# A change to a kernel

A Trainium2 kernel in raw Bass. Each change is traced through the code before it is run; then its result is given, and at the end why.

## The inputs

From the reference program:

~~~python
kernel_name = 'mk_perceiver_d1_seqx_r4_0eb1a5'
~~~

The reference program's inputs, by name, type and shape:

~~~text
x: float32 [1, 256, 256]
ctx_2048: float32 [1, 4096, 512]
mask_BxS2_if0: int32 [1, 4096]
L0_xattn_W_in: float32 [256, 256]
L0_xattn_b_in: float32 [256]
L0_xattn_g_res: float32 [256]
L0_xattn_g_init: float32 [512]
L0_attn_ln1_g: float32 [256]
L0_attn_ln1_b: float32 [256]
L0_attn_ln2_g: float32 [256]
L0_attn_ln2_b: float32 [256]
L0_attn_rms_in_w: float32 [256]
L0_attn_Wq: float32 [256, 256]
L0_attn_Wk: float32 [256, 256]
L0_attn_Wv: float32 [256, 512]
L0_attn_conv_q_w: float32 [256, 4]
L0_attn_conv_k_w: float32 [256, 4]
L0_attn_conv_v_w: float32 [512, 4]
L0_attn_Wa: float32 [256, 4]
L0_attn_dt_bias: float32 [4]
L0_attn_A_log: float32 [4]
L0_attn_Wb: float32 [256, 4]
L0_attn_Wg: float32 [256, 512]
L0_attn_o_norm_w: float32 [128]
L0_attn_Wo: float32 [512, 256]
L0_attn_W2: float32 [256, 256]
L0_attn_b2: float32 [256]
L0_ffn_Wr: float32 [256, 8]
L0_ffn_Wi: float32 [8, 256, 256]
L0_ffn_Wo: float32 [8, 256, 256]
~~~

## The kernel

This version passes the check below. Parts that the changes do not touch are left out, as marked.

~~~python
import concourse.bass as bass
from concourse import mybir
from contextlib import ExitStack
import numpy as np
T, D, P = 256, 256, 128
H, KD, VD, TAPS = 4, 64, 128, 4
E, LENS, CTXD = 8, 4096, 512
NBLK = T // P
LCOL = LENS // P
LN_EPS, RMS_EPS, QK_EPS = 1e-5, 1e-5, 1e-6
QC, KC, VC, GC, ABC, WCOLS = 0, 256, 512, 1024, 1536, 1544
LEVELS = (2, 4, 8, 16, 32)
ATANH = (1 / 15, 1 / 13, 1 / 11, 1 / 9, 1 / 7, 1 / 5, 1 / 3)
CONST = {}
_at = 0
for _name, _width in (("reset", 3 * LCOL), ("tri_lt", P), ("ident", P), ("iota16", 16), ("scol", 2),
                      ("mask_d", 16), ("mask_lt", 16), ("earlier", E * E), ("headones", 2),
                      ("decay", 3 * P), ("tri_le", P), ("tri_gt", P),
                      ("levels", 64 * (1 + len(LEVELS))), ("ident64", 64)):
    CONST[_name] = (_at, _at + _width)
    _at += _width
NFIRST = CONST["decay"][0]
NCONST = _at
G_RES, RMS_W, O_W, CONV, NCOLS = 0, 2, 4, 5, 5 + 8 * TAPS
R_GINIT, R_BIN, R_LN1G, R_LN1B, R_LN2G, R_LN2B, R_DTB, R_ALOG, NROWS = 0, 256, 512, 768, 1024, 1280, 1536, 1540, 1544
def shape_constants():
    c = np.zeros((P, NCONST), np.float32)
    def put(name, a):
        c[:a.shape[0], CONST[name][0]:CONST[name][1]] = a
# ... lines 30 to 37 left out
    L = np.where(lag >= 0, b * a ** np.maximum(lag, 0), 0.0)
# ... lines 39 to 41 left out
    for m in (1,) + LEVELS:
        up = (j[:, None] // m + 1 == j[None] // m) & (j[:, None] // m % 2 == 0)
        masks.append(np.tile(-up.astype(np.float32), (2, 1)))
    put("levels", np.concatenate(masks, 1))
    put("ident64", np.tile(np.eye(64), (2, 1)))
    put("headones", i[:, None] // KD == np.arange(2)[None])
    put("scol", i[:, None] + 1 + P * np.arange(2)[None])
    put("iota16", np.tile(np.arange(16), (P, 1)))
    put("earlier", np.tile((np.arange(E)[None] < np.arange(E)[:, None]).reshape(-1), (P, 1)))
    put("mask_d", np.eye(16))
    put("mask_lt", np.arange(16)[:, None] < np.arange(16)[None])
    put("reset", np.tile((np.arange(3 * LCOL) % LCOL != 0), (P, 1)))
    return c
def program(nc, A_x, A_ctx, A_lens, A_consts, A_cols, A_rows, A_b2, A_win, A_wcat, A_wo, A_w2, A_wr, A_wit, A_fwo, out):
    f32, f32r, bf16, i32 = mybir.dt.float32, mybir.dt.float32r, mybir.dt.bfloat16, mybir.dt.int32
    ALU, ACT, AX = mybir.AluOpType, mybir.ActivationFunctionType, mybir.AxisListType
    ctx = ExitStack()
    with ctx:
        def sb(name, shape, dt=f32):
            return ctx.enter_context(nc.sbuf_tensor(name, shape, dt))
        def sem(name):
            return ctx.enter_context(nc.semaphore(name))
        def sb_twice(name, later, shape, later_dt):
            with nc.sbuf_tensor(name, shape, f32) as first:
                pass
            return first, sb(later, shape, later_dt)
# ... lines 68 to 84 left out
        def C(name, parts=P):
            return consts[0:parts, CONST[name][0]:CONST[name][1]]
        ident = C("ident")
        def level_mask(i, r=slice(0, P)):
            at = CONST["levels"][0] + 64 * i
            return consts[r, at:at + 64].unsqueeze(1).broadcast_to([r.stop - r.start, H, 64])
# ... lines 91 to 140 left out
        vraw = sb("vraw", [P, 2, T])
        vtap = sb("vtap", [P, TAPS - 1, T])
        ksq = sb("ksq", [P, 2, T])
        qsq = sb("qsq", [P, 2, T])
        xa = sb("xa", [P, NBLK, H])
        nx = sb("nx", [P, NBLK, H])
        ea = sb("ea", [P, NBLK, 8])
# ... lines 148 to 162 left out
        AT2 = sb("AT2", [P, H, P])
        PT1 = sb("PT1", [P, H, T])
        PT2 = sb("PT2", [P, H, P])
        Ats = sb("Ats", [P, NBLK, H, P])
        X = sb("X", [P, NBLK, H, 64])
        XT = sb("XT", [P, NBLK, H, 64])
        U = sb("U", [P, NBLK, H, 64])
        U128 = sb("U128", [64, NBLK, H, 64])
        XTF = sb("XTF", [P, NBLK, H, P])
        vp = sb("vp", [P, NBLK, H, VD])
        F = sb("F", [P, NBLK, H, VD])
        R2 = sb("R2", [P, H, VD])
        qe = sb("qe", [P, NBLK, H])
        sg = sb("sg", [P, NBLK, H, VD])
        osq = gM
# ... lines 178 to 180 left out
        ors = sb("ors", [P, NBLK, H])
        og = Ats
        ogT = vp
        base = dep
# ... lines 185 to 188 left out
        h0 = z0
        h2 = z
        h2T = xT
        ge = sb("ge", [P, NBLK, D])
        x2 = sb("x2", [P, NBLK, D])
        wp = sb("wp", [P, 2, E, D])
        st3 = sb("st3", [P, NBLK, 6])
# ... lines 196 to 211 left out
        before = sb("before", [P, NBLK, E, E])
# ... lines 213 to 218 left out
        B = [ctx.enter_context(nc.psum_tensor(f"B{i}", [P, 512], f32)) for i in range(8)]
        names = """ld_x ld_ctx ld_lens ld_consts ld_cols ld_rows ld_b2 ld_win ld_wcat ld_wo ld_w2 ld_wr st_out
            ones_set eps_set var_a xn_ready cs_ready limbs_summed onehots_ready bounds_ready onehot_t dep_ready
            xb_ready x1_copied y_ready z0_ready var_1 z_ready hh_ready xT0 xT1 hT0 hT1 ctx_ss sd_ctx sd_a sd_b sd_z z_ss x_turned dep_done
            limb_offsets bound_counts cum_rows x1_done hh_turned ab_done gate_done ea_ready exp_a expA_ready
            decay_mm decay_exp masked_e ksq_ready kse_ready ksr_ready qsq_ready kk_done at_ready a_turned ats_ready
            x_base0 x_base1 xt_base0 xt_base1 u_done u_ready x_done x_ready xt_ready xt64_done xt64_ready u128_done u128_ready
            xt128_done xt128_ready xtf_diag v_turned vp_ready qk_done pt_ready qe_ready f_done r_done r_ready
            o_done osq_ready oms_ready sd_o og_ready og_turned ogt_ready enc_done base_ready var_2 sd_2 h2_ready
            h2_turned h2t0 h2t1 w2_done gelu_ready x2_ready var_3 rs_3 x3_ready x3_turned x3t0 x3t1 logits_done
            lsh_ready pe_ready moe_done moe_used wp_split wr_split x3_lo wgt_ready scaled_ready pair_ready wp_done wp_ready dve_step pool_step conv_pool conv_q
            f_ready0 f_ready1 g_masked0 g_masked1 g_ready gate_mm k0_done k1_done kss_done ld_first pool_set
            q0_done q1_done qss_done silu_k silu_q silu_v v01_done v23_done v_copied last_tapped conv_k conv_v""".split()
        S = {n: sem(n) for n in names}
        ld_moe = [sem(f"ld_moe{i}") for i in range(4)]
# ... lines 234 to 237 left out
        TAPPED = (2, 3, 0, 1, 5)
        gate_bank = (B[4], B[7])
        small = B[5]
        wp_bank = (B[6], B[7], B[6], B[5], B[6], B[4], B[5], B[3])
        UB, XB = (B[1], B[6]), (B[7], B[0])
# ... lines 243 to 251 left out
        moe_bank = (B[1], B[6], B[2], B[3])
        last_bank = (B[3], B[4])
        logit_bank = (B[5], B[4])
        ACT_PAIR = 1
        SUMS = E - 1
        @block.sync
        def _(sp_):
# ... lines 259 to 276 left out
        def _(pool):
            n = [0]
            def link(ins):
                ins.then_inc(S["pool_step"], 1)
                n[0] += 1
                pool.wait_ge(S["pool_step"], n[0])
            pool.memset(eps[:, 0:1], RMS_EPS)
            pool.memset(eps[:, 1:2], LN_EPS * LN_EPS)
            pool.memset(eps[:, 2:3], QK_EPS).then_inc(S["eps_set"], 1)
            pool.memset(ones[:], 1.0).then_inc(S["ones_set"], 1)
            pool.memset(minus_half[:], -0.5)
            link(pool.memset(half[:], 0.5))
            for b in range(NBLK):
                pool.memset(XTF[64:P, b, :, 0:64], 0.0).then_inc(S["pool_set"], 1)
                pool.wait_ge(S["pool_set"], b + 1)
            def split(hi, lo, of):
                link(pool.tensor_scalar(hi, of, 1.0, 0.0, ALU.mult, ALU.add))
                return pool.tensor_tensor(lo, of, hi.bitcast(f32), ALU.subtract)
            def split_wp(e):
                pool.wait_ge(S["wp_ready"], e + 1)
                split(wphi[:, e], wplo[:, e], wp[:, :, e]).then_inc(S["wp_split"], 1)
            pool.wait_ge(S["ld_x"], 16)
            pool.wait_ge(S["ld_rows"], 16)
            for b in range(NBLK):
                pool.tensor_tensor(xb[:, b], x_in[:, b], rows[:, R_BIN:R_BIN + D], ALU.add).then_inc(S["xb_ready"], 1)
            for e in range(3):
                split_wp(e)
            for i in range(2):
                pool.wait_ge(S["silu_k"], i + 1)
                pool.tensor_tensor(ksq[:, i], sv[:, 2 + i], sv[:, 2 + i], ALU.mult).then_inc(S["ksq_ready"], 1)
            pool.wait_ge(S["ld_consts"], 16)
            pool.wait_ge(S["g_ready"], 1)
            pool.tensor_tensor(gM[:, 1], C("tri_le").unsqueeze(1).broadcast_to([P, H, P]),
                               g[:, 1].unsqueeze(2).broadcast_to([P, H, P]), ALU.mult).then_inc(S["g_masked1"], 1)
            def convolve(tile, i):
                for lag in range(TAPS):
                    c = CONV + TAPS * tile + TAPS - 1 - lag
                    o = cv[:, tile] if lag == 0 else vtap[:, lag - 1, lag:T]
                    mul = pool.tensor_scalar(o, vraw[:, i, 0:T - lag], cols[:, c:c + 1], 0.0, ALU.mult, ALU.add)
                    link(mul)
                    if lag == 0:
                        continue
                    add = pool.tensor_tensor(cv[:, tile, lag:T], cv[:, tile, lag:T], o, ALU.add)
                    if lag < TAPS - 1:
                        link(add)
                add.then_inc(S["conv_pool"], 1)
# ... lines 323 to 326 left out
            pool.tensor_tensor(XT[:, 0], U[:, 0], C("ident64").unsqueeze(1).broadcast_to([P, H, 64]), ALU.add)\
                .then_inc(S["xt_base0"], 1)
            pool.wait_ge(S["v_copied"], 1)
            convolve(6, 0)
            pool.wait_ge(S["conv_pool"], 1)
            convolve(7, 1)
            pool.wait_ge(S["kse_ready"], 1)
            pool.tensor_tensor(ksr[:], kse[:], half[:], ALU.pow).then_inc(S["ksr_ready"], 1)
            for b in range(NBLK):
                pool.wait_ge(S["at_ready"], 4 * (b + 1))
                e = E1[:, :, 0:P] if b == 0 else E2[:]
                pool.tensor_tensor(e, e, C("tri_le").unsqueeze(1).broadcast_to([P, H, P]), ALU.mult)\
                    .then_inc(S["masked_e"], 1)
            pool.wait_ge(S["v_copied"], 2)
            pool.wait_ge(S["conv_pool"], 2)
# ... lines 342 to 357 left out
        def _(act):
# ... lines 359 to 365 left out
            def evac_wp(e):
                act.wait_ge(S["wp_done"], e + 1)
                act.activation(wp[:, :, e], wp_bank[e][:].rearrange("p (m d) -> p m d", m=2), ACT.Copy)\
                    .then_inc(S["wp_ready"], 1)
            act.wait_ge(S["var_a"], 1)
            act.activation(sd[:], mv[:, :, 1], ACT.Sqrt, scale=1.0 + RMS_EPS, bias=eps[:, 1:2]).then_inc(S["sd_a"], 1)
# ... lines 372 to 377 left out
            act.wait_ge(S["ld_cols"], 16)
            act.activation(xT[:, 1], B[1][:, 0:T], ACT.Copy, scale=cols[:, G_RES + 1:G_RES + 2]).then_inc(S["xT1"], 1)
            act.wait_ge(S["var_1"], 1)
            act.activation(sd1[:, 0], mv1[:, :, 1], ACT.Sqrt, bias=eps[:, 0:1]).then_inc(S["sd_b"], 1)
# ... lines 382 to 389 left out
            for b in range(NBLK):
                act.wait_ge(S["z0_ready"], b + 1)
                act.activation(x1[:, b], B[3 + b][:, 0:D], ACT.Copy).then_inc(S["x1_copied"], 1)
            act.wait_ge(S["hh_turned"], 2)
            act.activation(hT[:, 1], B[1][:, 0:T], ACT.Copy, scale=cols[:, RMS_W + 1:RMS_W + 2]).then_inc(S["hT1"], 1)
            evac_wp(1)
            evac_wp(2)
            act.wait_ge(S["ld_rows"], 16)
            act.activation(expA[:], rows[:, R_ALOG:R_ALOG + H], ACT.Exp).then_inc(S["expA_ready"], 1)
            def last_tap(tile, done):
                act.wait_ge(S[done], 1)
                at = tile_at.get(tile, 0)
                act.activation(cv[:, tile], tile_bank[tile][:, at:at + T], ACT.Copy,
                               scale=cols[:, CONV + TAPS * tile + 3:CONV + TAPS * tile + 4]).then_inc(S["last_tapped"], 1)
            def silu(tile, conv, done):
                act.wait_ge(S[conv[0]], conv[1])
                act.activation(sv[:, tile], cv[:, tile], ACT.Silu).then_inc(S[done], 1)
# ... lines 407 to 410 left out
            def silu_gate(b):
                act.wait_ge(S["gate_mm"], b + 1)
                act.activation(sg[:, b].rearrange("p h v -> p (h v)"), gate_bank[b][:], ACT.Silu)\
                    .then_inc(S["gate_done"], 1)
            def copy_v(i, done):
                act.wait_ge(S[done], 1)
                if i == 1:
                    act.wait_ge(S["conv_pool"], 1)
                act.activation(vraw[:, 0:2 - i].rearrange("p i t -> p (i t)"), B[4][:, 0:(2 - i) * T], ACT.Copy)\
                    .then_inc(S["v_copied"], 1)
# ... lines 421 to 424 left out
            def decay(i, o):
                act.wait_ge(S["decay_mm"], i + 1)
                act.activation(o, decay_bank[i][:].rearrange("p (h t) -> p h t", h=H), ACT.Exp)\
                    .then_inc(S["decay_exp"], 1)
            decay(0, E1[:, :, 0:P])
            decay(1, E2[:])
            copy_v(0, "v23_done")
            for b in range(NBLK):
                act.wait_ge(S["a_turned"], b + 1)
                act.activation(Ats[:, b].rearrange("p h t -> p (h t)"), XB[b][:], ACT.Copy).then_inc(S["ats_ready"], 1)
                if b == 0:
                    decay(2, E1[:, :, P:T])
            last_tap(0, "q0_done")
            for level in range(len(LEVELS)):
                for b in range(NBLK):
                    act.wait_ge(S["x_done"], 2 * level + b + 1)
                    if level == len(LEVELS) - 1:
                        act.wait_ge(S["xt64_done"], b + 1)
                    act.activation(X[:, b].rearrange("p h t -> p (h t)"), XB[b][:, 0:256], ACT.Copy)\
                        .then_inc(S["x_ready"], 1)
                if level == 0:
                    last_tap(1, "q1_done")
                if level == 1:
# ... lines 448 to 450 left out
                if level == 2:
                    silu(0, ("conv_q", 1), "silu_q")
                    silu(1, ("conv_q", 2), "silu_q")
                    evac_wp(3)
                if level == 3:
                    silu(4, ("conv_pool", 3), "silu_v")
                    silu(5, ("conv_v", 1), "silu_v")
                    silu(6, ("conv_pool", 1), "silu_v")
                    silu(7, ("conv_pool", 2), "silu_v")
            act.wait_ge(S["pool_set"], 2)
            for b in range(NBLK):
                act.wait_ge(S["xt64_ready"], b + 1)
                for i in range(2):
                    r = slice(64 * i, 64 * i + 64)
                    ins = act.activation(XTF[r, b, :, r], XT[r, b], ACT.Copy)
                ins.then_inc(S["xtf_diag"], 1)
            def square_o(b):
                for p_ in range(2):
                    act.wait_ge(S["o_done"], 2 * b + p_ + 1)
                    act.activation(osq[:, b, 2 * p_:2 * p_ + 2].rearrange("p h v -> p (h v)"),
                                   o_bank[b][p_][:, 0:256], ACT.Square).then_inc(S["osq_ready"], 1)
            for b in range(NBLK):
                for p_ in range(2):
                    act.wait_ge(S["f_done"], 2 * b + p_ + 1)
                    act.activation(F[:, b, 2 * p_:2 * p_ + 2].rearrange("p h v -> p (h v)"),
                                   f_bank[b][p_][:, 0:256], ACT.Copy).then_inc(S[f"f_ready{p_}"], 1)
                if b == 0:
                    act.activation(warm[:], eps[:, 0:1], ACT.Sqrt)
# ... lines 479 to 491 left out
            act.wait_ge(S["h2_turned"], 2)
            act.activation(h2T[:, 1], turn_bank[1][:, 0:T], ACT.Copy).then_inc(S["h2t1"], 1)
            evac_wp(5)
            for b in range(NBLK):
                act.wait_ge(S["w2_done"], b + 1)
                act.activation(ge[:, b], sum_bank[b][:, 0:D], ACT.Gelu).then_inc(S["gelu_ready"], 1)
            act.activation(warm[:], eps[:, 0:1], ACT.Exp)
            evac_wp(6)
            evac_wp(7)
            act.wait_ge(S["x3_turned"], 2)
            act.activation(x3hi[:, 1], turn_bank[1][:, 0:T], ACT.Copy).then_inc(S["x3t1"], 1)
            act.wait_ge(S["lsh_ready"], 1)
            act.activation(pe_[:], lsh[:], ACT.Exp).then_inc(S["pe_ready"], 1)
# ... lines 505 to 512 left out
        def _(pe):
            mm = pe.matmul
            def turn(src, banks, ready, done):
                for k in range(2):
                    for b in range(NBLK):
                        if k == 0:
                            pe.wait_ge(S[ready], b + 1)
                        ins = pe.transpose(banks[k][:, b * P:(b + 1) * P], src[:, b, k * P:(k + 1) * P], ident)
                    ins.then_inc(S[done], 1)
            def moe_product(e, halves=(0, 1)):
                if e == 2:
                    pe.wait_ge(S["wp_ready"], 1)
                pe.wait_ge(ld_moe[e // 2], 32)
                for m in halves:
                    for k in range(2):
                        ins = mm(wp_bank[e][:, m * D:(m + 1) * D], wit[:, e, k, m * P:(m + 1) * P], fwo[:, e, k],
                                 start=(k == 0), stop=(k == 1))
                if m == 1:
                    ins.then_inc(S["wp_done"], 1)
            pe.wait_ge(S["ld_first"], 16)
            pe.wait_ge(S["limbs_summed"], 1)
            mm(small[:, 0:3], C("tri_lt"), lscan[:, :, LCOL - 1], start=True, stop=True).then_inc(S["limb_offsets"], 1)
            turn(xn, (B[0], B[1]), "xn_ready", "x_turned")
            pe.wait_ge(S["xT0"], 1)
# ... lines 537 to 548 left out
            mm(B[2][:, D:2 * D], C("decay")[:, P:2 * P], cs[:, 0], start=True, stop=False)
            mm(B[2][:, D:2 * D], C("decay")[:, 2 * P:3 * P], cs[:, 1], start=False, stop=True).then_inc(S["dep_done"], 1)
            pe.wait_ge(S["bounds_ready"], 1)
            mm(small[:, 0:T], ones[0:16, :], cumr[:].rearrange("p a b -> p (a b)"), start=True, stop=True)\
# ... lines 553 to 575 left out
            def project(tile):
                at, c = tile_at.get(tile, 0), tile_col[tile]
                for k in range(2):
                    ins = mm(tile_bank[tile][:, at:at + T], wcat[:, k, c:c + P], hT[:, k], start=(k == 0), stop=(k == 1))
                return ins
# ... lines 581 to 583 left out
            for b in range(NBLK):
                if b == 1:
                    pe.wait_ge(S["wp_ready"], 2)
                for k in range(2):
                    ins = mm(gate_bank[b][:], hT[:, k, b * P:(b + 1) * P], wcat[:, k, GC:GC + H * VD],
                             start=(k == 0), stop=(k == 1))
                ins.then_inc(S["gate_mm"], 1)
            def squares(sq, col, done):
                for b in range(NBLK):
                    for i in range(2):
                        at = col + H * b + 2 * i
                        ins = mm(small[:, at:at + 2], sq[:, i, b * P:(b + 1) * P], C("headones"), start=True, stop=True)
                ins.then_inc(S[done], 1)
            def gram(a0, done, parities=(0, 1)):
                for odd in parities:
                    r = slice(64 * odd, 64 * odd + 64)
                    for blk in range(NBLK):
                        for i in range(2):
                            at, t = (2 * blk + i) * P, slice(blk * P, (blk + 1) * P)
                            ins = mm(gram_bank[odd][:, at:at + P], sv[r, 2 + i, t], sv[r, a0 + i, t],
                                     start=True, stop=True)
                    ins.then_inc(S[done], 1)
            def cross_gram(a0, done):
                for odd in range(2):
                    r = slice(64 * odd, 64 * odd + 64)
                    for i in range(2):
                        ins = mm(cross_bank[odd][:, i * P:(i + 1) * P], sv[r, 2 + i, 0:P], sv[r, a0 + i, P:T],
                                 start=True, stop=True)
                    ins.then_inc(S[done], 1)
# ... lines 613 to 625 left out
            def turn_a(b):
                pe.wait_ge(S["at_ready"], 4 * (b + 1))
                if b == 0:
                    pe.wait_ge(S["gate_done"], 2)
                for h in range(H):
                    src = AT1[:, h, 0:P] if b == 0 else AT2[:, h]
                    ins = pe.transpose(XB[b][:, h * P:(h + 1) * P], src, ident)
                ins.then_inc(S["a_turned"], 1)
            turn_a(0)
            pe.wait_ge(S["wp_ready"], 3)
            mm(decay_bank[2][:], C("tri_gt"), g[:, 0].unsqueeze(2).broadcast_to([P, H, P]), start=True, stop=False)
            mm(decay_bank[2][:], ones[:], gM[:, 1].rearrange("p h t -> p (h t)"), start=False, stop=True)\
                .then_inc(S["decay_mm"], 1)
            turn_a(1)
            pe.wait_ge(S["kse_ready"], 1)
            pe.wait_ge(S["v_copied"], 1)
            cross_gram(2, "kk_done")
            def tiles64(b, fn):
                for h in range(H):
                    for i in range(2):
                        ins = fn(h, slice(64 * i, 64 * i + 64))
                return ins
            def double_u(level, b):
                if level == 0:
                    pe.wait_ge(S["ats_ready"], b + 1)
                    pe.wait_ge(S[f"xt_base{b}"], 1)
                else:
                    pe.wait_ge(S["xt_ready"], 2 * (level - 1) + b + 1)
                tiles64(b, lambda h, r: mm(UB[b][r, 64 * h:64 * h + 64], Ats[r, b, h, r], XT[r, b, h],
                                           start=True, stop=True)).then_inc(S["u_done"], 1)
            def double_x(level, b):
                pe.wait_ge(S["u_ready"], 2 * level + b + 1)
                tiles64(b, lambda h, r: mm(XB[b][r, 64 * h:64 * h + 64], U[r, b, h], X[r, b, h],
                                           start=False, stop=True, skip_group_check=True))\
                    .then_inc(S["x_done"], 1)
            def turn_v(b):
                pe.wait_ge(S["silu_v"], 4)
                if b == 1:
                    pe.wait_ge(S["qe_ready"], 1)
                for h in range(H):
                    ins = pe.transpose(v_bank[b][:, h * P:(h + 1) * P], sv[:, 4 + h, b * P:(b + 1) * P], ident)
                ins.then_inc(S["v_turned"], 1)
            for level in range(len(LEVELS)):
                for b in range(NBLK):
                    double_u(level, b)
                    if level == 0:
                        pe.wait_ge(S[f"x_base{b}"], 1)
                        mm(XB[b][:, 0:256], ident, X[:, b].rearrange("p h t -> p (h t)"), start=True, stop=True,
                           skip_group_check=True)
                if level == 0:
                    project(0).then_inc(S["q0_done"], 1)
                if level == 1:
                    pe.wait_ge(S["at_ready"], 12)
                    project(4)
                if level == 2:
                    moe_product(3, (0,))
                if level == 4:
                    turn_v(0)
                for b in range(NBLK):
                    double_x(level, b)
                    if level == len(LEVELS) - 1:
                        tiles64(b, lambda h, r: mm(UB[b][r, 256 + 64 * h:256 + 64 * h + 64], X[r, b, h], U[r, b, h],
                                                   start=True, stop=True)).then_inc(S["xt64_done"], 1)
                if level == 0:
                    project(1).then_inc(S["q1_done"], 1)
                if level == 1:
                    project(5).then_inc(S["v01_done"], 1)
                if level == 2:
                    moe_product(3, (1,))
                if level == 3:
                    pe.wait_ge(S["silu_q"], 2)
                    gram(0, "qk_done", (0,))
                    pe.wait_ge(S["qsq_ready"], 2)
                    pe.wait_ge(S["wp_ready"], 4)
                    squares(qsq, 24, "qss_done")
                if level == 4:
                    turn_v(1)
            for b in range(NBLK):
                pe.wait_ge(S["xt64_ready"], b + 1)
                for h in range(H):
                    ins = mm(UB[b][0:64, 64 * h:64 * h + 64], Ats[64:P, b, h, 0:64], XT[64:P, b, h],
                             start=True, stop=True)
                ins.then_inc(S["u128_done"], 1)
            gram(0, "qk_done", (1,))
            for b in range(NBLK):
                pe.wait_ge(S["u128_ready"], b + 1)
                pe.wait_ge(S["x_ready"], 2 * len(LEVELS) - 1 + b)
                for h in range(H):
                    ins = mm(UB[b][0:64, 256 + 64 * h:256 + 64 * h + 64], X[0:64, b, h], U128[:, b, h],
                             start=True, stop=True)
                ins.then_inc(S["xt128_done"], 1)
            def heads(banks, p_, lhs, rhs, start=True, stop=True):
                for i in range(2):
                    h = 2 * p_ + i
                    ins = mm(banks[p_][:, i * VD:(i + 1) * VD], lhs(h), rhs[:, h], start=start, stop=stop,
                             skip_group_check=True)
                return ins
            pe.wait_ge(S["xt128_ready"], 1)
            pe.wait_ge(S["xtf_diag"], 1)
            pe.wait_ge(S["x_ready"], 2 * len(LEVELS))
            pe.wait_ge(S["vp_ready"], 1)
            for p_ in range(2):
                heads(f_bank[0], p_, lambda h: XTF[:, 0, h], vp[:, 0]).then_inc(S["f_done"], 1)
            pe.wait_ge(S["xt128_ready"], 2)
            for p_ in range(2):
                pe.wait_ge(S[f"f_ready{p_}"], 1)
                heads(r_bank, p_, lambda h: AT1[:, h, P:T], F[:, 0]).then_inc(S["r_done"], 1)
            pe.wait_ge(S["vp_ready"], 2)
            cross_gram(0, "qk_done")
            pe.wait_ge(S["xtf_diag"], 2)
            pe.wait_ge(S["xt128_ready"], 2)
            for p_ in range(2):
                pe.wait_ge(S["r_ready"], p_ + 1)
                heads(f_bank[1], p_, lambda h: XTF[:, 1, h], R2).then_inc(S["f_done"], 1)
            pe.wait_ge(S["pt_ready"], 8)
            for p_ in range(2):
                heads(o_bank[0], p_, lambda h: PT1[:, h, 0:P], F[:, 0]).then_inc(S["o_done"], 1)
            pe.wait_ge(S["pt_ready"], 12)
            for p_ in range(2):
                pe.wait_ge(S[f"f_ready{p_}"], 2)
# ... lines 746 to 752 left out
            for b in range(NBLK):
# ... lines 754 to 757 left out
                if b == 1:
                    pe.wait_ge(S["wp_ready"], 5)
                mm(sum_bank[b][:, 0:D], ident, y[:, b], start=True, stop=False)
            pe.wait_ge(S["ld_wo"], 16)
# ... lines 762 to 766 left out
            def add_b2(b):
                pe.wait_ge(S["base_ready"], b + 1)
                mm(sum_bank[b][:, 0:D], ones[0:1, :], b2row[:], start=True, stop=False)
# ... lines 770 to 786 left out
            pe.wait_ge(S["x3t1"], 1)
            def expert_pair(b, pair, x, wts, start=False, stop=False):
                for k in range(2):
                    ins = mm(moe_bank[pair][:].rearrange("p (e d) -> p e d", e=2), x[:, k, b * P:(b + 1) * P],
                             wts[:, 2 * pair:2 * pair + 2, k], start=(start and k == 0), stop=(stop and k == 1))
                return ins
            for b in range(NBLK):
                for pair in range(E // 2):
# ... lines 795 to 810 left out
                    if b == 0 and pair == 0:
                        pe.wait_ge(S["wr_split"], 1)
                        pe.wait_ge(S["wp_ready"], 7)
                        for x, width in ((x3hi, 2 * E), (x3lo, E)):
                            if x is x3lo:
# ... lines 816 to 822 left out
                    expert_pair(b, pair, x3hi, wplo)
                    expert_pair(b, pair, x3lo, wphi, stop=True).then_inc(S["moe_done"], 1)
        @block.vector
        def _(dve):
            n = [0]
            def mark(ins):
                ins.then_inc(S["dve_step"], 1)
                n[0] += 1
                return n[0]
            def need(k):
                dve.wait_ge(S["dve_step"], k)
            def link(ins):
                need(mark(ins))
# ... lines 836 to 941 left out
            def tap(tile, lag, done=None):
                if lag == 1:
                    dve.wait_ge(S["last_tapped"], TAPPED.index(tile) + 1)
                else:
                    need(tap_at[tile])
                c, at = CONV + TAPS * tile + TAPS - 1 - lag, tile_at.get(tile, 0)
                ins = stt(cv[:, tile, lag:T], tile_bank[tile][:, at:at + T - lag], cols[:, c:c + 1], cv[:, tile, lag:T],
                          ALU.mult, ALU.add)
                if lag < TAPS - 1:
                    tap_at[tile] = mark(ins)
                else:
                    ins.then_inc(S[done], 1)
# ... lines 954 to 990 left out
            link(dve.reciprocal(cfac[:], cden[:]))
            def scale_gram(blk, done, o, ready, parities=(0, 1)):
                dve.wait_ge(S[done], parities[-1] + 1)
                for h in range(parities[0], H, 3 - len(parities)):
                    at = (2 * blk + h // 2) * P
                    stt(o[:, h, 0:P], gram_bank[h % 2][:, at:at + P], cfac[:, blk, h:h + 1],
                        (E1, E2)[blk][:, h, 0:P], ALU.mult, ALU.mult).then_inc(S[ready], 1)
            def scale_cross(done, o, ready):
                dve.wait_ge(S[done], 4)
                for h in range(H):
                    at = h // 2 * P
                    stt(o[:, h, P:T], cross_bank[h % 2][:, at:at + P], cfac[:, 0, h:h + 1],
                        E1[:, h, P:T], ALU.mult, ALU.mult).then_inc(S[ready], 1)
            for b in range(NBLK):
                dve.wait_ge(S["decay_exp"], b + 1)
                scale_gram(b, "kk_done", (AT1, AT2)[b], "at_ready")
            dve.wait_ge(S["at_ready"], 8)
            for i in range(2):
                r = slice(64 * i, 64 * i + 64)
                k = mark(tt(U[r, 1], AT2[r, :, r], level_mask(0, r), ALU.mult))
            need(k)
            tt(XT[:, 1], U[:, 1], C("ident64").unsqueeze(1).broadcast_to([P, H, 64]), ALU.add)\
                .then_inc(S["xt_base1"], 1)
            for b in range(NBLK):
                dve.wait_ge(S[f"xt_base{b}"], 1)
                dve.transpose(X[:, b].rearrange("p h t -> p (h t)"),
                              XT[:, b].rearrange("p h t -> p (h t)")).then_inc(S[f"x_base{b}"], 1)
            def turned_v(b):
                dve.wait_ge(S["v_turned"], b + 1)
                tt(vp[:, b], v_bank[b][:].rearrange("p (h v) -> p h v", h=H),
                   ksr[:, b].unsqueeze(2).broadcast_to([P, H, VD]), ALU.mult).then_inc(S["vp_ready"], 1)
            for level in range(len(LEVELS)):
                last = level == len(LEVELS) - 1
                for b in range(NBLK):
                    dve.wait_ge(S["u_done"], 2 * level + b + 1)
                    if level >= 1:
                        dve.wait_ge(S["x_done"], 2 * (level - 1) + b + 1)
                    else:
                        dve.wait_ge(S[f"x_base{b}"], 1)
                    tt(U[:, b], UB[b][:, 0:256].rearrange("p (h t) -> p h t", h=H), level_mask(level + 1), ALU.mult)\
                        .then_inc(S["u_ready"], 1)
                if level == 0:
                    dve.wait_ge(S["decay_exp"], 3)
# ... lines 1034 to 1042 left out
                if level == 3:
                    tap(5, 2)
                    tap(5, 3, "conv_v")
                    for i in range(2):
                        dve.wait_ge(S["silu_q"], i + 1)
                        tt(qsq[:, i], sv[:, i], sv[:, i], ALU.mult).then_inc(S["qsq_ready"], 1)
                    dve.wait_ge(S["masked_e"], 2)
                if last:
                    dve.wait_ge(S["ksr_ready"], 1)
                    turned_v(0)
                    dve.wait_ge(S["qss_done"], 1)
                    ts(qe[:], small[:, 24:32].rearrange("p (b h) -> p b h", b=NBLK), QK_EPS, QK_EPS * KD, ALU.add,
                       ALU.mult).then_inc(S["qe_ready"], 1)
                for b in range(NBLK):
                    if not last:
                        dve.wait_ge(S["x_ready"], 2 * level + b + 1)
                        dve.transpose(XT[:, b].rearrange("p h t -> p (h t)"),
                                      X[:, b].rearrange("p h t -> p (h t)")).then_inc(S["xt_ready"], 1)
                    else:
                        dve.wait_ge(S["xt64_done"], b + 1)
                        for i in range(2):
                            r = slice(64 * i, 64 * i + 32)
                            ins = dve.tensor_copy(XT[r, b, :, 32:64],
                                                  UB[b][r, 256:512].rearrange("p (h t) -> p h t", h=H)[:, :, 32:64])
                        ins.then_inc(S["xt64_ready"], 1)
                if level == 3:
                    for blk in range(NBLK):
                        scale_gram(blk, "qk_done", (PT1, PT2)[blk], "pt_ready", (0,))
            for b in range(NBLK):
                dve.wait_ge(S["u128_done"], b + 1)
                ts(U128[:, b], UB[b][0:64, 0:256].rearrange("p (h t) -> p h t", h=H), -1.0, None, ALU.mult)\
                    .then_inc(S["u128_ready"], 1)
            for b in range(NBLK):
                dve.wait_ge(S["xt128_done"], b + 1)
                dve.tensor_copy(XTF[0:64, b, :, 64:P], UB[b][0:64, 256:512].rearrange("p (h t) -> p h t", h=H))\
                    .then_inc(S["xt128_ready"], 1)
            turned_v(1)
            scale_gram(0, "qk_done", PT1, "pt_ready", (1,))
            dve.wait_ge(S["vp_ready"], 2)
            for p_ in range(2):
# ... lines 1083 to 1086 left out
            scale_cross("qk_done", PT1, "pt_ready")
            dve.wait_ge(S["qe_ready"], 1)
            dve.wait_ge(S["gate_done"], 2)
            for b in range(NBLK):
                dve.wait_ge(S["osq_ready"], 2 * (b + 1))
                link(dve.tensor_reduce(oms[:, b], osq[:, b], AX.X, ALU.add))
                stt(omv[:, b], oms[:, b], 1.0 / VD, qe[:, b], ALU.mult, ALU.add).then_inc(S["oms_ready"], 1)
                dve.wait_ge(S["sd_o"], b + 1)
                link(dve.reciprocal(ors[:, b], osd[:, b]))
# ... lines 1096 to 1113 left out
            for b in range(NBLK):
                dve.wait_ge(S["gelu_ready"], b + 1)
                tt(x2[:, b], ge[:, b], base[:, b], ALU.add).then_inc(S["x2_ready"], 1)
                dve.wait_ge(S["x2_ready"], b + 1)
                link(dve.bn_stats(st3[:, b], x2[:, b]))
# ... lines 1119 to 1129 left out
            def over(a):
                return a.unsqueeze(2).broadcast_to([P, NBLK, E])
# ... lines 1132 to 1176 left out
def kernel(**inputs):
# ... lines 1178 to 1182 left out
    def tiles(m, n):
        return _np.ascontiguousarray(m.reshape(n, P, -1).transpose(1, 0, 2))
    def columns(v, n):
        return v.reshape(n, P).T
    def taps(m, n):
        return m.reshape(n, P, TAPS).transpose(1, 0, 2).reshape(P, n * TAPS)
# ... lines 1189 to 1209 left out
    args = [nc.dram_tensor(f"in_{k}", v.shape, _mybir.dt.from_np(v.dtype), kind="ExternalInput").ap()
            for k, v in arrays.items()]
    args.append(nc.dram_tensor("out_0", (T, D), _mybir.dt.float32, kind="ExternalOutput").ap())
# ... lines 1213 to 1216 left out
~~~

## The check

Each version is built for the chip and then run in the instruction-level simulator with its race detector on. The run must end, and the outputs must be finite and agree with the reference within bounds. A version can fail by a data race, a semaphore race, a deadlock, NaN or inf, wrong values, a read of memory that it has not written, or a refusal by the build. The simulator fills memory that was never written with NaN and refuses most reads of bytes that still belong to an earlier tile.

## Change 1, to the kernel above

~~~diff
--- before.py
+++ after.py
@@ -141,7 +141,7 @@
         vraw = sb("vraw", [P, 2, T])
         vtap = sb("vtap", [P, TAPS - 1, T])
         ksq = sb("ksq", [P, 2, T])
-        qsq = sb("qsq", [P, 2, T])
+        qsq = ksq
         xa = sb("xa", [P, NBLK, H])
         nx = sb("nx", [P, NBLK, H])
         ea = sb("ea", [P, NBLK, 8])
@@ -164,7 +164,8 @@
         PT1 = sb("PT1", [P, H, T])
         PT2 = sb("PT2", [P, H, P])
         Ats = sb("Ats", [P, NBLK, H, P])
-        X = sb("X", [P, NBLK, H, 64])
+        Acorner = sb("Acorner", [P, NBLK, H, 64])
+        X = sb("X", [P, NBLK, H, P])
         XT = sb("XT", [P, NBLK, H, 64])
         U = sb("U", [P, NBLK, H, 64])
         U128 = sb("U128", [64, NBLK, H, 64])
@@ -189,7 +190,7 @@
         h0 = z0
         h2 = z
         h2T = xT
-        ge = sb("ge", [P, NBLK, D])
+        ge = y
         x2 = sb("x2", [P, NBLK, D])
         wp = sb("wp", [P, 2, E, D])
         st3 = sb("st3", [P, NBLK, 6])
@@ -222,7 +223,7 @@
             xb_ready x1_copied y_ready z0_ready var_1 z_ready hh_ready xT0 xT1 hT0 hT1 ctx_ss sd_ctx sd_a sd_b sd_z z_ss x_turned dep_done
             limb_offsets bound_counts cum_rows x1_done hh_turned ab_done gate_done ea_ready exp_a expA_ready
             decay_mm decay_exp masked_e ksq_ready kse_ready ksr_ready qsq_ready kk_done at_ready a_turned ats_ready
-            x_base0 x_base1 xt_base0 xt_base1 u_done u_ready x_done x_ready xt_ready xt64_done xt64_ready u128_done u128_ready
+            x_base0 x_base1 xt_base0 xt_base1 u_done u_ready xt_done x_ready xt_ready x64_done x64_ready u128_done u128_ready
             xt128_done xt128_ready xtf_diag v_turned vp_ready qk_done pt_ready qe_ready f_done r_done r_ready
             o_done osq_ready oms_ready sd_o og_ready og_turned ogt_ready enc_done base_ready var_2 sd_2 h2_ready
             h2_turned h2t0 h2t1 w2_done gelu_ready x2_ready var_3 rs_3 x3_ready x3_turned x3t0 x3t1 logits_done
@@ -252,6 +253,7 @@
         moe_bank = (B[1], B[6], B[2], B[3])
         last_bank = (B[3], B[4])
         logit_bank = (B[5], B[4])
+        ZEROED = 5
         ACT_PAIR = 1
         SUMS = E - 1
         @block.sync
@@ -286,9 +288,12 @@
             pool.memset(ones[:], 1.0).then_inc(S["ones_set"], 1)
             pool.memset(minus_half[:], -0.5)
             link(pool.memset(half[:], 0.5))
-            for b in range(NBLK):
-                pool.memset(XTF[64:P, b, :, 0:64], 0.0).then_inc(S["pool_set"], 1)
-                pool.wait_ge(S["pool_set"], b + 1)
+            pool.memset(XTF[64:P, :, :, 0:64], 0.0).then_inc(S["pool_set"], 1)
+            for j, m in enumerate((Ats, X)):
+                for i in range(2):
+                    pool.wait_ge(S["pool_set"], 2 * j + i + 1)
+                    pool.memset(m[64 * i:64 * i + 64, :, :, 64 - 64 * i:P - 64 * i], 0.0).then_inc(S["pool_set"], 1)
+            pool.wait_ge(S["pool_set"], ZEROED)
             def split(hi, lo, of):
                 link(pool.tensor_scalar(hi, of, 1.0, 0.0, ALU.mult, ALU.add))
                 return pool.tensor_tensor(lo, of, hi.bitcast(f32), ALU.subtract)
@@ -429,19 +434,28 @@
             decay(0, E1[:, :, 0:P])
             decay(1, E2[:])
             copy_v(0, "v23_done")
+            act.wait_ge(S["pool_set"], ZEROED)
             for b in range(NBLK):
                 act.wait_ge(S["a_turned"], b + 1)
-                act.activation(Ats[:, b].rearrange("p h t -> p (h t)"), XB[b][:], ACT.Copy).then_inc(S["ats_ready"], 1)
+                a_ts = XB[b][:].rearrange("p (h t) -> p h t", h=H)
+                for i in range(2):
+                    r = slice(64 * i, 64 * i + 64)
+                    act.activation(Ats[r, b, :, r], a_ts[r, :, r], ACT.Copy).then_inc(S["ats_ready"], 1)
+                act.activation(Acorner[64:P, b], a_ts[64:P, :, 0:64], ACT.Copy).then_inc(S["ats_ready"], 1)
                 if b == 0:
                     decay(2, E1[:, :, P:T])
             last_tap(0, "q0_done")
             for level in range(len(LEVELS)):
                 for b in range(NBLK):
-                    act.wait_ge(S["x_done"], 2 * level + b + 1)
-                    if level == len(LEVELS) - 1:
-                        act.wait_ge(S["xt64_done"], b + 1)
-                    act.activation(X[:, b].rearrange("p h t -> p (h t)"), XB[b][:, 0:256], ACT.Copy)\
-                        .then_inc(S["x_ready"], 1)
+                    act.wait_ge(S["xt_done"], 2 * level + b + 1)
+                    if level < len(LEVELS) - 1:
+                        act.activation(XT[:, b].rearrange("p h t -> p (h t)"), XB[b][:, 0:256], ACT.Copy)\
+                            .then_inc(S["xt_ready"], 1)
+                        continue
+                    for i in (1, 0):
+                        r = slice(64 * i, 64 * i + 64)
+                        act.activation(XTF[r, b, :, r], XB[b][r, 0:256].rearrange("p (h t) -> p h t", h=H), ACT.Copy)\
+                            .then_inc(S["xtf_diag"], 1)
                 if level == 0:
                     last_tap(1, "q1_done")
                 if level == 1:
@@ -451,19 +465,12 @@
                 if level == 2:
                     silu(0, ("conv_q", 1), "silu_q")
                     silu(1, ("conv_q", 2), "silu_q")
+                if level == 3:
                     evac_wp(3)
-                if level == 3:
                     silu(4, ("conv_pool", 3), "silu_v")
                     silu(5, ("conv_v", 1), "silu_v")
                     silu(6, ("conv_pool", 1), "silu_v")
                     silu(7, ("conv_pool", 2), "silu_v")
-            act.wait_ge(S["pool_set"], 2)
-            for b in range(NBLK):
-                act.wait_ge(S["xt64_ready"], b + 1)
-                for i in range(2):
-                    r = slice(64 * i, 64 * i + 64)
-                    ins = act.activation(XTF[r, b, :, r], XT[r, b], ACT.Copy)
-                ins.then_inc(S["xtf_diag"], 1)
             def square_o(b):
                 for p_ in range(2):
                     act.wait_ge(S["o_done"], 2 * b + p_ + 1)
@@ -640,24 +647,25 @@
             pe.wait_ge(S["kse_ready"], 1)
             pe.wait_ge(S["v_copied"], 1)
             cross_gram(2, "kk_done")
-            def tiles64(b, fn):
-                for h in range(H):
-                    for i in range(2):
-                        ins = fn(h, slice(64 * i, 64 * i + 64))
-                return ins
             def double_u(level, b):
                 if level == 0:
-                    pe.wait_ge(S["ats_ready"], b + 1)
+                    pe.wait_ge(S["ats_ready"], 3 * (b + 1))
                     pe.wait_ge(S[f"xt_base{b}"], 1)
                 else:
                     pe.wait_ge(S["xt_ready"], 2 * (level - 1) + b + 1)
-                tiles64(b, lambda h, r: mm(UB[b][r, 64 * h:64 * h + 64], Ats[r, b, h, r], XT[r, b, h],
-                                           start=True, stop=True)).then_inc(S["u_done"], 1)
-            def double_x(level, b):
+                for h in range(H):
+                    ins = mm(UB[b][:, 64 * h:64 * h + 64], Ats[:, b, h], XT[:, b, h], start=True, stop=True)
+                ins.then_inc(S["u_done"], 1)
+            def double_xt(level, b):
                 pe.wait_ge(S["u_ready"], 2 * level + b + 1)
-                tiles64(b, lambda h, r: mm(XB[b][r, 64 * h:64 * h + 64], U[r, b, h], X[r, b, h],
-                                           start=False, stop=True, skip_group_check=True))\
-                    .then_inc(S["x_done"], 1)
+                if level == 0:
+                    pe.wait_ge(S[f"x_base{b}"], 2)
+                else:
+                    pe.wait_ge(S["x_ready"], 4 * (level - 1) + 2 * (b + 1))
+                for h in range(H):
+                    ins = mm(XB[b][:, 64 * h:64 * h + 64], X[:, b, h], U[:, b, h],
+                             start=False, stop=True, skip_group_check=True)
+                ins.then_inc(S["xt_done"], 1)
             def turn_v(b):
                 pe.wait_ge(S["silu_v"], 4)
                 if b == 1:
@@ -669,49 +677,50 @@
                 for b in range(NBLK):
                     double_u(level, b)
                     if level == 0:
-                        pe.wait_ge(S[f"x_base{b}"], 1)
-                        mm(XB[b][:, 0:256], ident, X[:, b].rearrange("p h t -> p (h t)"), start=True, stop=True,
+                        mm(XB[b][:, 0:256], ident, XT[:, b].rearrange("p h t -> p (h t)"), start=True, stop=True,
                            skip_group_check=True)
                 if level == 0:
                     project(0).then_inc(S["q0_done"], 1)
                 if level == 1:
                     pe.wait_ge(S["at_ready"], 12)
                     project(4)
-                if level == 2:
-                    moe_product(3, (0,))
+                if level == 3:
+                    moe_product(3, (1,))
                 if level == 4:
+                    pe.wait_ge(S["qsq_ready"], 2)
+                    pe.wait_ge(S["wp_ready"], 4)
+                    squares(qsq, 24, "qss_done")
                     turn_v(0)
                 for b in range(NBLK):
-                    double_x(level, b)
+                    double_xt(level, b)
                     if level == len(LEVELS) - 1:
-                        tiles64(b, lambda h, r: mm(UB[b][r, 256 + 64 * h:256 + 64 * h + 64], X[r, b, h], U[r, b, h],
-                                                   start=True, stop=True)).then_inc(S["xt64_done"], 1)
+                        for h in range(H):
+                            ins = mm(UB[b][0:64, 256 + 64 * h:256 + 64 * h + 64], U[0:64, b, h], X[0:64, b, h, 0:64],
+                                     start=True, stop=True)
+                        ins.then_inc(S["x64_done"], 1)
                 if level == 0:
                     project(1).then_inc(S["q1_done"], 1)
                 if level == 1:
                     project(5).then_inc(S["v01_done"], 1)
                 if level == 2:
-                    moe_product(3, (1,))
+                    moe_product(3, (0,))
                 if level == 3:
                     pe.wait_ge(S["silu_q"], 2)
                     gram(0, "qk_done", (0,))
-                    pe.wait_ge(S["qsq_ready"], 2)
-                    pe.wait_ge(S["wp_ready"], 4)
-                    squares(qsq, 24, "qss_done")
-                if level == 4:
-                    turn_v(1)
-            for b in range(NBLK):
-                pe.wait_ge(S["xt64_ready"], b + 1)
+            def last_u(b):
+                pe.wait_ge(S["xtf_diag"], 2 * b + 1)
+                pe.wait_ge(S["x64_ready"], b + 1)
                 for h in range(H):
-                    ins = mm(UB[b][0:64, 64 * h:64 * h + 64], Ats[64:P, b, h, 0:64], XT[64:P, b, h],
+                    ins = mm(UB[b][0:64, 64 * h:64 * h + 64], Acorner[64:P, b, h], XTF[64:P, b, h, 64:P],
                              start=True, stop=True)
                 ins.then_inc(S["u128_done"], 1)
-            gram(0, "qk_done", (1,))
+            last_u(0)
+            turn_v(1)
+            last_u(1)
             for b in range(NBLK):
                 pe.wait_ge(S["u128_ready"], b + 1)
-                pe.wait_ge(S["x_ready"], 2 * len(LEVELS) - 1 + b)
                 for h in range(H):
-                    ins = mm(UB[b][0:64, 256 + 64 * h:256 + 64 * h + 64], X[0:64, b, h], U128[:, b, h],
+                    ins = mm(UB[b][0:64, 256 + 64 * h:256 + 64 * h + 64], X[0:64, b, h, 0:64], U128[:, b, h],
                              start=True, stop=True)
                 ins.then_inc(S["xt128_done"], 1)
             def heads(banks, p_, lhs, rhs, start=True, stop=True):
@@ -721,18 +730,17 @@
                              skip_group_check=True)
                 return ins
             pe.wait_ge(S["xt128_ready"], 1)
-            pe.wait_ge(S["xtf_diag"], 1)
-            pe.wait_ge(S["x_ready"], 2 * len(LEVELS))
+            pe.wait_ge(S["xtf_diag"], 4)
             pe.wait_ge(S["vp_ready"], 1)
             for p_ in range(2):
                 heads(f_bank[0], p_, lambda h: XTF[:, 0, h], vp[:, 0]).then_inc(S["f_done"], 1)
+            gram(0, "qk_done", (1,))
             pe.wait_ge(S["xt128_ready"], 2)
             for p_ in range(2):
                 pe.wait_ge(S[f"f_ready{p_}"], 1)
                 heads(r_bank, p_, lambda h: AT1[:, h, P:T], F[:, 0]).then_inc(S["r_done"], 1)
             pe.wait_ge(S["vp_ready"], 2)
             cross_gram(0, "qk_done")
-            pe.wait_ge(S["xtf_diag"], 2)
             pe.wait_ge(S["xt128_ready"], 2)
             for p_ in range(2):
                 pe.wait_ge(S["r_ready"], p_ + 1)
@@ -1011,10 +1019,14 @@
             need(k)
             tt(XT[:, 1], U[:, 1], C("ident64").unsqueeze(1).broadcast_to([P, H, 64]), ALU.add)\
                 .then_inc(S["xt_base1"], 1)
+            def turn_xt(b, ready):
+                for i in range(2):
+                    r = slice(64 * i, 64 * i + 64)
+                    dve.transpose(X[r, b, :, r], XT[r, b]).then_inc(S[ready], 1)
+            dve.wait_ge(S["pool_set"], ZEROED)
             for b in range(NBLK):
                 dve.wait_ge(S[f"xt_base{b}"], 1)
-                dve.transpose(X[:, b].rearrange("p h t -> p (h t)"),
-                              XT[:, b].rearrange("p h t -> p (h t)")).then_inc(S[f"x_base{b}"], 1)
+                turn_xt(b, f"x_base{b}")
             def turned_v(b):
                 dve.wait_ge(S["v_turned"], b + 1)
                 tt(vp[:, b], v_bank[b][:].rearrange("p (h v) -> p h v", h=H),
@@ -1024,9 +1036,7 @@
                 for b in range(NBLK):
                     dve.wait_ge(S["u_done"], 2 * level + b + 1)
                     if level >= 1:
-                        dve.wait_ge(S["x_done"], 2 * (level - 1) + b + 1)
-                    else:
-                        dve.wait_ge(S[f"x_base{b}"], 1)
+                        dve.wait_ge(S["xt_done"], 2 * (level - 1) + b + 1)
                     tt(U[:, b], UB[b][:, 0:256].rearrange("p (h t) -> p h t", h=H), level_mask(level + 1), ALU.mult)\
                         .then_inc(S["u_ready"], 1)
                 if level == 0:
@@ -1043,31 +1053,28 @@
                 if level == 3:
                     tap(5, 2)
                     tap(5, 3, "conv_v")
+                if last:
+                    dve.wait_ge(S["masked_e"], 2)
+                    for blk in range(NBLK):
+                        scale_gram(blk, "qk_done", (PT1, PT2)[blk], "pt_ready", (0,))
+                    dve.wait_ge(S["ksr_ready"], 1)
+                    dve.wait_ge(S["qss_done"], 1)
+                    ts(qe[:], small[:, 24:32].rearrange("p (b h) -> p b h", b=NBLK), QK_EPS, QK_EPS * KD, ALU.add,
+                       ALU.mult).then_inc(S["qe_ready"], 1)
+                    turned_v(0)
+                for b in range(NBLK):
+                    if not last:
+                        dve.wait_ge(S["xt_ready"], 2 * level + b + 1)
+                        turn_xt(b, "x_ready")
+                    else:
+                        dve.wait_ge(S["x64_done"], b + 1)
+                        dve.tensor_copy(X[32:64, b, :, 0:32],
+                                        UB[b][32:64, 256:512].rearrange("p (h t) -> p h t", h=H)[:, :, 0:32])\
+                            .then_inc(S["x64_ready"], 1)
+                if level == 3:
                     for i in range(2):
                         dve.wait_ge(S["silu_q"], i + 1)
                         tt(qsq[:, i], sv[:, i], sv[:, i], ALU.mult).then_inc(S["qsq_ready"], 1)
-                    dve.wait_ge(S["masked_e"], 2)
-                if last:
-                    dve.wait_ge(S["ksr_ready"], 1)
-                    turned_v(0)
-                    dve.wait_ge(S["qss_done"], 1)
-                    ts(qe[:], small[:, 24:32].rearrange("p (b h) -> p b h", b=NBLK), QK_EPS, QK_EPS * KD, ALU.add,
-                       ALU.mult).then_inc(S["qe_ready"], 1)
-                for b in range(NBLK):
-                    if not last:
-                        dve.wait_ge(S["x_ready"], 2 * level + b + 1)
-                        dve.transpose(XT[:, b].rearrange("p h t -> p (h t)"),
-                                      X[:, b].rearrange("p h t -> p (h t)")).then_inc(S["xt_ready"], 1)
-                    else:
-                        dve.wait_ge(S["xt64_done"], b + 1)
-                        for i in range(2):
-                            r = slice(64 * i, 64 * i + 32)
-                            ins = dve.tensor_copy(XT[r, b, :, 32:64],
-                                                  UB[b][r, 256:512].rearrange("p (h t) -> p h t", h=H)[:, :, 32:64])
-                        ins.then_inc(S["xt64_ready"], 1)
-                if level == 3:
-                    for blk in range(NBLK):
-                        scale_gram(blk, "qk_done", (PT1, PT2)[blk], "pt_ready", (0,))
             for b in range(NBLK):
                 dve.wait_ge(S["u128_done"], b + 1)
                 ts(U128[:, b], UB[b][0:64, 0:256].rearrange("p (h t) -> p h t", h=H), -1.0, None, ALU.mult)\
~~~

### Trace

1. The diff, in order.
 - `qsq = ksq` drops one [P,2,T] buffer.
 - `Acorner` is added, and `X` grows to [P,NBLK,H,P].
 - `ge = y`.
 - Semaphore names change: `x_done`, `xt64_done`, `xt64_ready` become `xt_done`, `x64_done`, `x64_ready`. `ZEROED = 5` is added.
 - Pool: memsets of corners of `XTF`, `Ats`, `X`.
 - ACT: `Ats` diagonals and `Acorner` from `XB`; `XT` from `XB` per level; `XTF` diagonals from `XB` at the last level; `evac_wp(3)` moves to level 3.
 - PE: full-width `double_u` and `double_xt`; `x64` products in `UB` columns 256:512; `last_u`; `squares`, `moe_product(3)`, `turn_v(1)` and `gram(0,...,(1,))` move.
 - DVE: `turn_xt`, moved `scale_gram` and `qsq`, one `tensor_copy` into `X`.

2. Space, bytes per partition: `qsq` -2048, `ge` -2048, `X` 2048 to 4096, `Acorner` +2048. Net zero.

3. Pool counts. The `XTF` memset gives 1. The loop waits 1, 2, 3, 4 and increments to 2, 3, 4, 5; the closing wait is 5. For i=0 the slice is rows 0:64, columns 64:128; for i=1 rows 64:128, columns 0:64. These are exactly the off-diagonal corners. ACT waits `ZEROED` before writing `Ats`, and DVE waits it before `turn_xt`. All five increments come from one engine, each after a wait for the previous. SBUF memset is legal on GpSimd.

4. Is the new algebra equal to the old? Old: U = Ats^T XT per 64 block, then X += U^T X. New `double_u` uses `Ats[:, b, h]`, block diagonal, against stacked `XT[:, b, h]`: rows 64i.. of the output sum only block i. `double_xt` has lhsT `X`, rhs `U`, so XT += X^T U, the transpose of the old update. `XB` is seeded by `ident` times `XT` with start=True, so its written bits are set and later start=False matmuls add. Equal.

5. Is a 32×32 block transpose enough for a 64 block? VectorE transposes 32×32 blocks independently, per the Trainium skill. `turn_xt` runs for the base and after levels 0 to 3, that is masks up to 16, whose results stay inside 32 blocks; the off-diagonal 32 blocks are zero. The level 32 off-diagonal is not turned: `x64` computes U^T X, and `tensor_copy(X[32:64, b, :, 0:32], ...)` takes rows 32:64, columns 0:32. The old code copied XT rows 0:32, columns 32:64, the transposed position. Only `X[0:64]` is read afterwards (by `xt128`), so leaving block 1 alone is harmless. The output `X[r, b, :, r]` is a [64,4,64] view with row step 128 against a contiguous [64,4,64] input; the old call flattened to two dims. Shapes match and 64 divides by 32, but whether the builder takes three dims here is not shown.

6. Level counts. `ats_ready`: three per block, waits 3 and 6. `x_base{b}`: two, wait 2. `xt_done`: 2·level+b+1, from 1,2 to 9,10; ACT waits the same. `xt_ready`: 1..8 over levels 0 to 3; PE at level 4 waits 7, 8; DVE at level 3 waits 7, 8. `x_ready`: four per level; PE at level 1 waits 2, 4, at level 4 waits 14, 16, and DVE at level 3 raises it to 14, 16. `xtf_diag`: i=1 comes first, so `2 * b + 1` covers rows 64:128, just what `last_u` reads; 4 at the end.

7. Does ACT overwrite `XT[b]` while it is still read? The readers are PE `double_u`, the seed matmul and DVE `turn_xt` of the previous level. ACT waits `xt_done`, which PE raises after all its reads (matmuls complete in order) and after waiting `x_ready` or `x_base`, raised by the transposes. Ordered. DVE rewrites `X[b]` after `xt_ready`, hence after `xt_done`. `U[b]` is rewritten after `xt_done` of the previous level. At level 0 the dropped `x_base` wait on DVE guarded no reader of `U`: Pool's read of `U[:, 0]` precedes `xt_base0`, which PE waits before `u_done`.

8. PSUM. PE writes `XB[b]` again only after `u_ready`, which follows `double_u`, which waited ACT's `xt_ready`. The seed overwrites the turned A only after `ats_ready` reached 3(b+1), `Acorner` included. At the last level `x64` writes `UB[b]` after `u_ready`, so DVE has finished reading columns 0:256; `last_u` waits `x64_ready`, and `xt128` waits `u128_ready`. No bank pair is left unordered.

9. The old f-head wait on `x_ready` 10 freed `XB`; now `xtf_diag` 4 means ACT has finished reading both `XB`. `f_bank`, `v_bank` and `gram_bank` are left out. The moved `gram(1)` runs later on PE, before DVE's `qk_done` 2; DVE's preceding work (u128, xt128, `turned_v(1)`) needs nothing from it. The f heads and `gram(1)` swap places, but previously too neither waited for `pt_ready` between them, so a shared bank would already have lost the gram data.

10. Does level 4 deadlock? PE waits `qsq_ready` 2: DVE issues it at the end of level 3, after `xt_ready` 8, from PE level 3 and ACT. `wp_ready` 4: ACT level 3 after `wp_done` 4, from `moe_product(3, (1,))` at PE level 3 before `double_xt`. `silu_v` 4 needs `conv_v`, raised by DVE at the start of level 3, and Pool's convolutions. DVE last: `qk_done` 1 and `qss_done` precede PE's later waits; `turned_v(0)` needs `v_turned` 1, before `x64_done`. PE `turn_v(1)` waits `qe_ready`, after `x64_ready` 1, both reachable. No cycle. B[5] holds product 3 until `wp_ready` 4, and `squares` waits for that.

11. `qsq = ksq`: could DVE overwrite it before PE's `squares(ksq)` reads? The issuing line is left out, but PE waits `kse_ready`, which derives from those sums, before `cross_gram(2, "kk_done")`, and `scale_cross` waits `kk_done` 4; the consumer call sits in the left-out level 0 lines, with `at_ready` 12 awaited by PE at level 1. DVE writes `qsq` at level 3, afterwards.

12. `ge = y`: PE reads `y` in `mm(sum_bank[b], ident, y[:, b])`, before `add_b2` and w2. ACT writes `ge` after `w2_done`, later on PE; each w2 depends on `base_ready`, so the earlier sums are finished for both blocks. Definition and any late reader of `y` are left out.

13. Weighing: no fault found. Dropped names could matter only in unseen lines. The riskiest access is ACT's rewrite of `XT[b]` at levels 0 to 3, closed by `act.wait_ge(S["xt_done"], 2 * level + b + 1)` together with PE's `x_base` or `x_ready` wait. The remaining doubts are the three-dim transpose at build and the hidden use of `y`. The forecast is a pass.

Verdict before the run: it passes the check (chance of passing: 82 in 100).

### Result

The version passed the check.

## Why change 1 passed

A near version failed with a data race:

~~~text
RaceCondition: Serialization hazard (Pool instruction with Q7 core 0 writing SBUF partitions 64-79 then Pool instruction with Q7 core 4 writing SBUF partitions 64-79): the earlier instruction is Pool instruction #15 and engine Pool is only synchronized with Pool instructions through #10 when the current instruction issues; two Q7 cores both reading, or both writing, the same 16 SBUF partitions at the same time can corrupt data and hang the Pool engine (seen on trn2 hardware). Make the Pool engine wait for the earlier instruction's completion before it issues the current one.
Earlier instruction:
[cut]
~~~

From that version to this one:

~~~diff
--- before.py
+++ after.py
@@ -290,7 +290,9 @@
             link(pool.memset(half[:], 0.5))
             pool.memset(XTF[64:P, :, :, 0:64], 0.0).then_inc(S["pool_set"], 1)
-            for m in (Ats, X):
+            for j, m in enumerate((Ats, X)):
                 for i in range(2):
+                    pool.wait_ge(S["pool_set"], 2 * j + i + 1)
                     pool.memset(m[64 * i:64 * i + 64, :, :, 64 - 64 * i:P - 64 * i], 0.0).then_inc(S["pool_set"], 1)
+            pool.wait_ge(S["pool_set"], ZEROED)
             def split(hi, lo, of):
                 link(pool.tensor_scalar(hi, of, 1.0, 0.0, ALU.mult, ALU.add))
~~~

The place most easily broken is the Pool prologue, where memsets with start partition 64 are followed by work on all 128 partitions. Pool cores count from the operand's start partition: in a memset of `64:P`, core 0 writes partitions 64-79, while in `pool.tensor_tensor(xb[:, b], ...)`, which starts at partition 0, core 4 writes them. The message gives the deciding rule: two cores must not both write the same 16 partitions unless Pool has waited for the earlier instruction. The Trainium skill agrees that consecutive Pool instructions are no barrier between cores.

The near version issued the five memsets with no wait for their completion before the next Pool work. Its message names Pool #15, synchronized only through #10. Five instructions after #10, which is likely the linked `half` memset, makes #15 likely `X`'s memset of rows 64:128, and the later one likely the first `xb` add.

Here `pool.wait_ge(S["pool_set"], ZEROED)` holds Pool until all five increments have landed. The waits inside the loop separate memsets that, by the core map, never put two cores on one partition group; that line alone was not run. The earlier passing kernel was protected by `pool.wait_ge(S["pool_set"], b + 1)` after each `XTF` memset.

On a chip. No chip run of this version is shown, and a pass in the simulator leaves that open.

The trace in hindsight. The forecast was right. Step 3 decided the riskiest place: it counted the increments to 5 and quoted the closing wait, but used it only for ACT and DVE, never for the cores of Pool's own next instruction. The last step named the `XT[b]` rewrite as riskiest instead.



Steps 9, 11 and 12 rested partly on left-out lines: the banks `f_bank` and `gram_bank`, the line that raises `kse_ready`, and the w2 code. The pass settles, for the build and simulator, the three-dimensional `dve.transpose` doubt, the reuse of `y` for `ge`, and dropped names in unseen lines.

To carry over. When Pool memsets are added or regrouped on operands that start at partition 64, check that Pool itself waits for their completion before its next instruction whose operand starts at partition 0 and reaches those partitions.
